# A change to a kernel

A Trainium2 kernel in raw Bass. Each change is traced through the code before it is run; then its result is given, and at the end why.

## The inputs

From the reference program:

~~~python
kernel_name = 'mk_gnn_preln_d1_gnn_r8_646952'
_drawn_inputs = setup_inputs
def setup_inputs(seed: int=0):
    np.random.seed(seed)
    _w = jnp.asarray
    def _rec_inputs():
        import jax
        import jax.numpy as jnp
        _gk = jax.random.key(seed)
        x = -0.000202 + 1 * jax.random.normal(jax.random.fold_in(_gk, 1), (12500, 64), jnp.float32)
        src = jax.random.randint(jax.random.fold_in(_gk, 2), (200000,), 0, 12500, jnp.int32)
        dst = jax.random.randint(jax.random.fold_in(_gk, 3), (200000,), 0, 12500, jnp.int32)
        _o = jnp.argsort(dst, stable=True)
        src = src[_o]
        dst = dst[_o]
        edge_attr_64 = -8.16379e-05 + 0.999858 * jax.random.normal(jax.random.fold_in(_gk, 12), (200000, 64), jnp.float32)
        return (x, src, dst, edge_attr_64)
    x, src, dst, edge_attr_64 = _rec_inputs()
    def _L0_gnn_setup():
        import jax, jax.numpy as jnp
        import numpy as np
        N_NODES = 12500
        N_EDGES = 200000
        IN_SIZE = 64
        OUT_SIZE = 64
        N_HEADS = 2
        NEG_SLOPE = 0.2
        BN_EPS = 1e-05
        key = jax.random.key(seed)
        ks = jax.random.split(key, 8)
        atom = jax.random.normal(ks[0], (N_NODES, IN_SIZE), dtype=jnp.float32)
        bond = jax.random.normal(ks[1], (N_EDGES, IN_SIZE), dtype=jnp.float32)
        W = jax.random.normal(ks[2], (IN_SIZE, OUT_SIZE * N_HEADS), dtype=jnp.float32) * 0.1
        attn_l = jax.random.normal(ks[3], (N_HEADS, OUT_SIZE), dtype=jnp.float32) * 0.1
        attn_r = jax.random.normal(ks[4], (N_HEADS, OUT_SIZE), dtype=jnp.float32) * 0.1
        bn_gamma = jnp.ones((OUT_SIZE,), dtype=jnp.float32)
        bn_beta = jnp.zeros((OUT_SIZE,), dtype=jnp.float32)
        src = jax.random.randint(ks[5], (N_EDGES,), 0, N_NODES, dtype=jnp.int32)
        dst = jax.random.randint(ks[6], (N_EDGES,), 0, N_NODES, dtype=jnp.int32)
        return {'atom': atom, 'bond': bond, 'W': W, 'attn_l': attn_l, 'attn_r': attn_r, 'bn_gamma': bn_gamma, 'bn_beta': bn_beta, 'src': src, 'dst': dst}
    _L0_gnn_all = _L0_gnn_setup()
    _L0_gnn_in = {k: v for k, v in _L0_gnn_all.items() if k in ('W', 'attn_l', 'attn_r', 'bn_gamma', 'bn_beta')}
    del _L0_gnn_all
    return {'x': x, 'src': src, 'dst': dst, 'edge_attr_64': edge_attr_64, 'L0_gnn_W': _L0_gnn_in['W'], 'L0_gnn_attn_l': _L0_gnn_in['attn_l'], 'L0_gnn_attn_r': _L0_gnn_in['attn_r'], 'L0_gnn_bn_gamma': _L0_gnn_in['bn_gamma'], 'L0_gnn_bn_beta': _L0_gnn_in['bn_beta']}
def setup_inputs(seed=0):
    import zlib
    import numpy as np
    out = dict(_drawn_inputs(seed))
    spreads = {'L0_gnn_bn_gamma': (1.0, 0.2), 'L0_gnn_bn_beta': (0.0, 0.1)}
    factors = {}
    for name, (base, spread) in spreads.items():
        noise = np.random.default_rng([zlib.crc32(name.encode()), seed]).standard_normal(out[name].shape)
        drawn = base * np.exp(spread * noise) if base else spread * noise
        out[name] = jnp.asarray(drawn.astype(out[name].dtype))
    for name, factor in factors.items():
        out[name] = (out[name] * factor).astype(out[name].dtype)
    return out
~~~

## The kernel

This version passes the check below. Parts that the changes do not touch are left out, as marked.

~~~python
import concourse.bass as bass
from concourse import mybir
from contextlib import ExitStack
N, E, F, H = 12500, 200000, 64, 2
P = 128
EPP = 2
GROUP = P * EPP
WIN = 32
CG = 16
CT = CG * EPP
NQ = 4
GQ, TQ = CG // NQ, CT // NQ
AHEAD = 8
RAW = 2
CHUNK = CG * GROUP
NCH = -(-E // CHUNK)
NGR = -(-E // GROUP)
NGP = NCH * CG
RP = 112
RG = NGP // RP
assert RP * RG == NGP
FULL = E // GROUP
TAIL = E - FULL * GROUP
assert TAIL % EPP == 0 and FULL + 1 == NGR
EPAD = NGP * GROUP
NACC = N + WIN
NP_, NB = 125, 100
assert NP_ * NB == N
PS = (0, 112, 125)
EW_ROWS = 12512
F1 = F + 1
BIG = 1.0e37
NEG_SLOPE, LN_EPS, BN_EPS = 0.2, 1e-5, 1e-5
BP = 96
GT = 125
SROW = H + H * (F + 1)
assert E % GT == 0 and N % GT == 0
NR = 2
ZBL = NP_ * NR
NZ = N // ZBL
assert NZ * ZBL == N
LAG = 2
ZIN = NZ - 1
def z_upto(c):
    return max(0, min(c - LAG + 1 + 2 * (c == NCH - 1), ZIN))
def gnn_kernel(nc, x, src, dst, ea, W, attn_l, attn_r, gamma, beta, out):
    f32, i32 = mybir.dt.float32, mybir.dt.int32
    ALU, ACT, AX = mybir.AluOpType, mybir.ActivationFunctionType, mybir.AxisListType
    def view(ap, dims, off=0):
        return bass.AP(ap.tensor, ap.offset + off, [list(ap.ap[0])] + [list(d) for d in dims])
    with ExitStack() as ctx:
        def sb(name, shape, dt=f32):
            return ctx.enter_context(nc.sbuf_tensor(name, shape, dt))
        def sem(name):
            return ctx.enter_context(nc.semaphore(name))
        h_tab = nc.dram_tensor("h_tab", (N, F), f32, kind="Internal").ap()
        er_tab = nc.dram_tensor("er_tab", ((EW_ROWS + WIN) * H,), f32, kind="Internal").ap()
        er_win = nc.dram_tensor("er_win", (EW_ROWS, WIN * H), f32, kind="Internal").ap()
        dst_pad = nc.dram_tensor("dst_pad", (EPAD + 2,), i32, kind="Internal").ap()
        state_tab = nc.dram_tensor("state_tab", (N, SROW), f32, kind="Internal").ap()
        acc = sb("acc", [P, H, NACC])
        accf = acc[:, :, :].rearrange("p h n -> p (h n)")
        SLOT = CT * F
        work = sb("work", [P, 2 * SLOT + NZ * NR * F])
        assert NZ * NR * F >= 3 * SLOT
        gat = [view(work[:, :], [[F, CT], [1, F]], i * SLOT) for i in (0, 2)]
        edge = [view(work[:, :], [[F, CT], [1, F]], i * SLOT) for i in (1, 3, 4)]
        assert (NCH - 1) % 2 == 0 and (NCH - 1) % 3 == 0
        xres = view(work[:, :], [[NR * F, NZ], [1, NR * F]], 2 * SLOT)
        zT = view(accf, [[ZBL, NZ], [1, NP_]])
        onehot = sb("onehot", [P, 2, CT, WIN])
        scaled = sb("scaled", [P, CT, H, WIN])
        eT = sb("eT", [P, CG, P])
        ohT = sb("ohT", [P, CG // 2, P])
        srcI = sb("srcI", [P, NGP, EPP], i32)
        rel = sb("rel", [P, NGP, EPP])
        er_bd = sb("er_bd", [P, NGP, EPP, H])
        ident = sb("ident", [P, P])
        ones = sb("ones", [P, P])
        iota_i = sb("iota_i", [P, WIN], i32)
        iota = sb("iota", [P, WIN])
        neg1 = sb("neg1", [1, 1], i32)
        zero1 = sb("zero1", [P, 1])
        wlr = sb("wlr", [P, 2 * H])
        wl2 = sb("wl2", [P, EPP * H])
        wr2 = sb("wr2", [P, EPP * H])
        wb = sb("wb", [P, H, F])
        flag = sb("flag", [P, 1], i32)[BP:BP + 1]
        flag_n = sb("flag_n", [P, 2])[BP:BP + 1]
        wz = sb("wz", [F1, H, F1])
        gb = sb("gb", [P, 2])
        R2 = H * CG
        s_raw = sb("s_raw", [P, H, CG, EPP])
        s_lr = sb("s_lr", [P, H, CG, EPP])
        sdif = sb("sdif", [P, H, CG, EPP])
        p_e = sb("p_e", [P, H, CT])
        drow2_i = sb("drow2_i", [R2, GROUP + 2], i32)
        drow = sb("drow", [R2, GROUP + 2])
        pen = sb("pen", [R2, GROUP + 1])
        pen_first = sb("pen_first", [R2, GROUP])
        pen_last = sb("pen_last", [R2, GROUP])
        fw = sb("fw", [R2, GROUP])
        bw = sb("bw", [R2, GROUP])
        mx = sb("mx", [R2, GROUP])
        link = sb("link", [R2, 2])
        row_ends = (fw[:, GROUP - 1:GROUP], bw[:, 0:1], pen[:, 0:1], link[:, 0:1], pen[:, GROUP:GROUP + 1], link[:, 1:2])
        tail_in = sb("tail_in", [1, H, CG + 1])
        head_in = sb("head_in", [1, H, CG + 1])
        cin = sb("cin", [1, H, CG])
        cout = sb("cout", [1, H, CG])
        cc = sb("cc", [R2, 2])
        fmax = sb("fmax", [1, H, 1])
        fdif = sb("fdif", [1, H])
        fexp = sb("fexp", [1, H])
        rden = sb("rden", [P, NR, H])
        zw = sb("zw", [P, NR, H, F])
        zd = sb("zd", [P, NR, F])
        zn = sb("zn", [P, 2, NR, F])
        zz = sb("zz", [P, NR, F])
        col = sb("col", [P, 6])
        MU, VAR, STD, REC, SCALE, SHIFT = (slice(i, i + 1) for i in range(6))
        zmean = sb("zmean", [P, NR, F])
        zdev = sb("zdev", [P, NR, F])
        TAILC, HEADC, CONNF, LINKF, CONNB, LINKB = range(6)
        xln = view(accf, [[F, NB], [1, F]])
        tln = view(accf, [[F, NB], [1, F]], NB * F)
        o = 2 * NB * F
        srow_i = view(accf, [[GROUP, RG], [1, GROUP]], o).bitcast(i32)
        srow = view(accf, [[GROUP, RG], [1, GROUP]], o + RG * GROUP)
        GW = GROUP + 1
        drw_i = view(accf, [[GW, RG], [1, GW]], o + 2 * RG * GROUP).bitcast(i32)
        drw = view(accf, [[GW, RG], [1, GW]], o + 2 * RG * GROUP + RG * GW)
        erg = view(accf, [[WIN * H, RG], [1, WIN * H]], o + 2 * RG * GROUP + 2 * RG * GW)
        taken = [o + 2 * RG * GROUP + 2 * RG * GW + RG * WIN * H]
        def lend(*dims):
            size = 1
            for d in dims:
                size *= d
            taken[0] += size
            assert taken[0] <= H * NACC
            step_, ap = size, []
            for d in dims:
                step_ //= d
                ap.append([step_, d])
            return view(accf, ap, taken[0] - size)
        padc = lend(EPAD + 1 - E)[0:1].bitcast(i32)
        zrow = lend((EW_ROWS + WIN - N) * H)[0:1]
        Wd, alb, arb, wtmp = (lend(H * F) for _ in range(4))
        wB = lend(H, P)[0:F]
        odd = srow[0:RP]
        odd_n = lend(2)
        ln_a, ln_b, ln_m, er = lend(NB), lend(NB), lend(NB), lend(NB, H)
        quarter = lend(RP, EPP)
        g_mean, g_var = lend(CT), lend(CT)
        g_sq = view(accf, [[F, CT], [1, F]], NB * F + RG * H * P)
        assert RG * H * P + CT * F <= NB * F
        mu = scaled[:, 0, :, :].rearrange("p h w -> p (h w)")
        due = lend(3, NCH - LAG)[BP:BP + 1]
        due_all = lend(NCH - LAG).bitcast(i32)
        due_i = due_all[BP:BP + 1]
        bases = lend(NGP)[BP:BP + 1].bitcast(i32)
        sq0, rows1 = NB * F + RG * H * P, o + 2 * RG * GROUP
        CLEAR = [(taken[0], H * NACC), (0, NB * F), (sq0, rows1), (NB * F, sq0), (rows1, taken[0])]
        given = [0]
        def piece(*dims):
            size = 1
            for d in dims:
                size *= d
            given[0] += size
            assert given[0] <= 2 * SLOT
            step_, ap = size, []
            for d in dims:
                step_ //= d
                ap.append([step_, d])
            return view(work[:, :], ap, given[0] - size)[0:GT]
        g_src, g_dst, g_to, g_row_i = (piece(n).bitcast(i32) for n in (1, 1, 1, GT))
        g_row, g_same, g_apart, g_below, g_tmp = (piece(GT) for _ in range(5))
        g_dstf, g_dup, g_h, g_ea, g_er = piece(1), piece(1), piece(F), piece(F), piece(H)
        g_e, g_prod, g_s, g_diag, g_sb = piece(F1), piece(F), piece(H), piece(H, GT), piece(H, GT)
        g_mx, g_dif, g_ex, g_u = piece(H), piece(2 * H), piece(2 * H), piece(H, F1)
        g_old, g_new, g_init = piece(SROW), piece(SROW), piece(SROW)
        pt = [ctx.enter_context(nc.psum_tensor(f"pt{i}", [P, 512], f32)) for i in range(2)]
        p_s = ctx.enter_context(nc.psum_tensor("p_s", [P, 512], f32))
        p_m = ctx.enter_context(nc.psum_tensor("p_m", [P, 512], f32))
        p_r = ctx.enter_context(nc.psum_tensor("p_r", [P, 512], f32))
        p_q = ctx.enter_context(nc.psum_tensor("p_q", [P, 512], f32))
        po = [ctx.enter_context(nc.psum_tensor(f"po{i}", [P, 512], f32)) for i in range(2)]
        S_ps = p_s[:, 0:CT * H]
        M_ps = p_m[:, 0:CT * H]
        sT_ps = p_r[0:R2, 0:GROUP]
        row_ps = p_r[0:1, GROUP:GROUP + 6 * R2]
        cc_ps = p_r[0:R2, GROUP + 6 * R2:GROUP + 6 * R2 + 2]
        out_banks = [pt[0], pt[1], p_m, p_r, p_q, po[0], po[1]]
        fb_ps = p_m[0:F1, 256:256 + H]
        QS = [(0, 24), (24, 48), (48, 72), (72, 100)]
        TURN = [(b, min(b + 4, NZ)) for b in range(0, NZ, 4)]
        AFF = [(0, 4), (4, 8), (8, 16), (16, 24), (24, 36), (36, NZ)]
        OUT = [(0, 16), (16, 32), (32, 44), (44, NZ)]
        x_in = [sem(f"x_in{i}") for i in range(len(QS))]
        w_in = sem("w_in")
        src0_in = sem("src0_in")
        src_in = sem("src_in")
        dpad_in = sem("dpad_in")
        drw_in = sem("drw_in")
        bases_in = sem("bases_in")
        ea_in = [sem(f"ea_in{i}") for i in range(3)]
        drow_in = sem("drow_in")
        gat_in = [[sem(f"gat_in{q}_{k}") for k in range(NQ)] for q in range(2)]
        htab_in = sem("htab_in")
        ertab_in = sem("ertab_in")
        erwin_in = sem("erwin_in")
        erg_in = sem("erg_in")
        xres_in = sem("xres_in")
        out_in = sem("out_in")
        const_ok = sem("const_ok")
        ident_ok = sem("ident_ok")
        pad_zeroed = sem("pad_zeroed")
        ln_centred = sem("ln_centred")
        ln_squared = sem("ln_squared")
        ln_var = sem("ln_var")
        ln_root = sem("ln_root")
        h_ok = sem("h_ok")
        wr_ok = sem("wr_ok")
        wl_turned = sem("wl_turned")
        src0_rows = sem("src0_rows")
        src_rows = sem("src_rows")
        dst_rows = sem("dst_rows")
        rows_turned = sem("rows_turned")
        srcI0_ok = sem("srcI0_ok")
        srcI_ok = sem("srcI_ok")
        rel_ok = sem("rel_ok")
        hT_made = sem("hT_made")
        hT_ok = sem("hT_ok")
        er_rounds = sem("er_rounds")
        er_ok = sem("er_ok")
        erg_spread = sem("erg_spread")
        raw_var = sem("raw_var")
        raw_root = sem("raw_root")
        odd_ok = sem("odd_ok")
        odd_sum = sem("odd_sum")
        flag_ok = sem("flag_ok")
        lent_free = sem("lent_free")
        acc_zeroed = sem("acc_zeroed")
        v_steps = sem("v_steps")
        e_ok = sem("e_ok")
        onehot_ok = sem("onehot_ok")
        tiles_turned = sem("tiles_turned")
        tiles_ok = sem("tiles_ok")
        scores_made = sem("scores_made")
        scores_ok = sem("scores_ok")
        drow_free = sem("drow_free")
        leaky_ok = sem("leaky_ok")
        scores_turned = sem("scores_turned")
        scans_ok = sem("scans_ok")
        ends_turned = sem("ends_turned")
        carry_ok = sem("carry_ok")
        carry_turned = sem("carry_turned")
        open_diff = sem("open_diff")
        open_exp = sem("open_exp")
        open_all = sem("open_all")
        max_ok = sem("max_ok")
        max_turned = sem("max_turned")
        diff_ok = sem("diff_ok")
        p_ok = sem("p_ok")
        scaled_ok = sem("scaled_ok")
        sums_made = sem("sums_made")
        sums_added = sem("sums_added")
        z_made = sem("z_made")
        z_ok = sem("z_ok")
        zT_made = sem("zT_made")
        zT_ok = sem("zT_ok")
        bn_step = sem("bn_step")
        bn_sum = sem("bn_sum")
        bn_root = sem("bn_root")
        root_warm = sem("root_warm")
        bn_ok = sem("bn_ok")
        z_normed = sem("z_normed")
        z_back = sem("z_back")
        y_ok = sem("y_ok")
        q_init = sem("q_init")
        q_cleared = sem("q_cleared")
        q_src = sem("q_src")
        q_dst = sem("q_dst")
        q_row = sem("q_row")
        q_ea = sem("q_ea")
        q_h = sem("q_h")
        q_er = sem("q_er")
        q_old = sem("q_old")
        q_diag = sem("q_diag")
        q_scores = sem("q_scores")
        q_diff = sem("q_diff")
        q_exp = sem("q_exp")
        q_terms = sem("q_terms")
        q_sum = sem("q_sum")
        q_new = sem("q_new")
        q_stored = sem("q_stored")
        q_free = sem("q_free")
        q_state_in = sem("q_state_in")
        q_state_turned = sem("q_state_turned")
        q_state_ok = sem("q_state_ok")
        q_done = sem("q_done")
        r_steps = sem("r_steps")
        r_made = sem("r_made")
        r_ok = sem("r_ok")
        r_turned = sem("r_turned")
        r_kept = sem("r_kept")
        tln_rep = view(accf, [[1, RG * H * P]], NB * F)
        def base_regs(c, g0, g1):
            return list(nc.values_load_multi_w_load_instructions(
                bases[0:1, c * CG + g0:c * CG + g1], engines=[mybir.EngineType.DVE], min_val=0, max_val=N,
                skip_runtime_bounds_check_because="bases was clamped to [0, N] when it was made")[1])
        def groups_in(c):
            return min(CG, NGR - c * CG)
        def sums_of(c):
            return [(0, 8), (8, groups_in(c))]
        def groups_of(c, k):
            return range(k * GQ, min((k + 1) * GQ, groups_in(c)))
        def gathers_upto(c, k):
            return sum(EPP * len(groups_of(i, k)) for i in range(c % 2, c + 1, 2))
        def bond_dmas(c):
            return 2 if (c + 1) * CHUNK > E else 1
        def bonds_upto(c):
            return sum(bond_dmas(i) for i in range(c % 3, c + 1, 3))
        RB = 512 // (RP * EPP)
        BATCH = [(g, min(RG, g + RB)) for g in range(0, RG, RB)]
        NRT = len(BATCH)
        def columns(t, g0, g1):
            return view(t[:, g0 * RP, :], [[RP * EPP, g1 - g0], [1, EPP], [EPP, RP]])
        def bank_rows(n, sets):
            return pt[n % 2][:, 0:sets * EPP * RP].rearrange("p (g j k) -> p g j k", j=EPP, k=RP)
        def if_flag(eng, which):
            eng.wait_ge(flag_ok, 1)
            r = nc.values_load(flag, engines=[which], min_val=0, max_val=1)
            return eng.If(r != 0)
        def z_bank(b):
            return {NZ - 4: po[0], NZ - 3: po[1], NZ - 1: po[0]}.get(b, p_q)
        assert z_upto(NCH - 2) == NZ - 4
        def z_turned(b):
            return z_bank(b)[:, NR * H * F1:NR * H * F1 + NP_]
        def z_seen(c):
            return list(range(z_upto(c - 2), z_upto(c - 1)))
        HT = [(i, min(i + 4, NB // EPP)) for i in range(0, NB // EPP, 4)]
        HT_OF = [[n for n, (i, _) in enumerate(HT) if b0 <= i * EPP < b1] for b0, b1 in QS]
        assert all(EPP * HT[n][1] <= b1 for ns, (_, b1) in zip(HT_OF, QS) for n in ns)
        def hT(n):
            return view(eT[:, :, :], [[NP_, 4], [1, NP_]], (n % NQ) * 4 * P)
        def ht_bank(n):
            return view(pt[n % 2][:, :], [[NP_, 4], [1, NP_]])
        ENG = mybir.EngineType
        block = ctx.enter_context(nc.Block())
        @block.sync
        def _(sp):
# ... lines 353 to 396 left out
            for p0, p1 in zip(PS, PS[1:]):
                sp.dma_start(er_tab[0:N * H].rearrange("(p b) -> p b", b=NB * H)[p0:p1],
                             er[p0:p1].rearrange("p b h -> p (b h)")).then_inc(ertab_in, 16)
            sp.dma_start(er_tab[N * H:(EW_ROWS + WIN) * H].rearrange("(p e) -> p e", p=1), zrow[:, :]).then_inc(ertab_in, 16)
            sp.wait_ge(ertab_in, 48)
            sp.dma_start(er_win[:, :], bass.AP(er_tab.tensor, 0, [[H, EW_ROWS], [1, WIN * H]])).then_inc(erwin_in, 16)
            for c in range(1, NCH):
                load_chunk(c)
# ... lines 405 to 432 left out
        def _(pool):
            nc.gpsimd.memset(padc[:, :], N).then_inc(const_ok, 1)
            nc.gpsimd.memset(neg1[:, :], -1).then_inc(const_ok, 1)
            nc.gpsimd.memset(ident[:, :], 0.0).then_inc(const_ok, 1)
            nc.gpsimd.iota(iota_i[:, :], [[1, WIN]], base=0, channel_multiplier=0).then_inc(const_ok, 1)
            pool.wait_ge(const_ok, 4)
            nc.gpsimd.affine_select(out=ident[:, :], in_=ident[:, :], compare_op=ALU.not_equal, fill=1.0, base=0,
                                    pattern=[[-1, P]], channel_multiplier=1).then_inc(ident_ok, 1)
            nc.gpsimd.iota(due_all[:, 0:NCH - LAG - 1], [[ZBL, NCH - LAG - 1]], base=ZBL, channel_multiplier=0
                           ).then_inc(const_ok, 1)
            c = NCH - 1
            nc.gpsimd.iota(due_all[:, c - LAG:c - LAG + 1], [[0, 1]], base=ZBL * z_upto(c), channel_multiplier=0
                           ).then_inc(const_ok, 1)
            def gather(c, k):
                q = c % 2
                if c >= 2:
                    pool.wait_ge(e_ok, NQ * (c - 2) + k + 1)
                for g in groups_of(c, k):
                    for j in range(EPP):
                        pool.indirect_dma_start(out=gat[q][:, g * EPP + j, :], out_offset=None,
                                                in_=x if c < RAW else h_tab,
                                                in_offset=bass.IndirectOffsetOnAxis(ap=srcI[:, c * CG + g, j:j + 1], axis=0)
                                                ).then_inc(gat_in[q][k], 16)
# ... lines 456 to 474 left out
                def wait_for(producer, count):
                    pool.wait_ge(producer, count)
                    pool.sem_clear(producer)
# ... lines 478 to 497 left out
        def _(act):
# ... lines 499 to 510 left out
            def square(i):
                b0, b1 = QS[i]
                act.wait_ge(ln_centred, i + 1)
                nc.scalar.activation(xln[0:NP_, b0:b1], tln[0:NP_, b0:b1], ACT.Square).then_inc(ln_squared, 1)
            def root(i):
                b0, b1 = QS[i]
                act.wait_ge(ln_var, i + 1)
                nc.scalar.activation(ln_b[0:NP_, b0:b1], ln_a[0:NP_, b0:b1], ACT.Sqrt).then_inc(ln_root, 1)
            def evacuate(n):
                act.wait_ge(hT_made, n + 1)
                if n >= NQ:
                    act.wait_ge(er_rounds, n - NQ + 1)
                w = HT[n][1] - HT[n][0]
                nc.scalar.activation(hT(n)[:, 0:w, :], ht_bank(n)[:, 0:w, :], ACT.Copy).then_inc(hT_ok, 1)
            def root_of_gathered(c):
                act.wait_ge(raw_var, c + 1)
                nc.scalar.activation(g_var, g_var, ACT.Sqrt).then_inc(raw_root, 1)
# ... lines 528 to 557 left out
            def front(c, k):
                if c:
                    act.wait_ge(scores_made, NQ * (c - 1) + k + 1)
                for dest, n in ((eT[:, GQ * k:GQ * (k + 1), :], GQ), (ohT[:, GQ // 2 * k:GQ // 2 * (k + 1), :], GQ // 2)):
                    n_tr[0] += 1
                    act.wait_ge(tiles_turned, n_tr[0])
                    nc.scalar.activation(dest, pt[(n_tr[0] - 1) % 2][:, 0:n * P].rearrange("p (a b) -> p a b", b=P),
                                         ACT.Copy).then_inc(tiles_ok, 1)
            def z_keep(b, turned, kept):
                act.wait_ge(turned, b + 1)
                nc.scalar.activation(zT[:, b, :], z_turned(b), ACT.Copy).then_inc(kept, 1)
            for k in range(NQ - 1):
                front(0, k)
            for c in range(NCH):
# ... lines 572 to 589 left out
                if c:
                    act.wait_ge(scaled_ok, c)
                nc.scalar.activation(p_e[:, :, :], sdif[:, :, :, :].rearrange("p h g j -> p h (g j)"), ACT.Exp
                                     ).then_inc(p_ok, 1)
                if c + 1 < NCH:
# ... lines 595 to 612 left out
        def _(pe):
            mm = nc.tensor.matmul
            def z_block(b, made, kept):
                before = [a for a in range(b) if z_bank(a) is z_bank(b)]
                if before:
                    pe.wait_ge(kept, before[-1] + 1)
                for r in range(NR):
                    for hd in range(H):
                        c0 = (r * H + hd) * F1
                        m = mm(z_bank(b)[0:NP_, c0:c0 + F1], view(acc[0:F1, hd, 0:1], [[NR, NP_]], b * ZBL + r),
                               wz[:, hd, :], start=True, stop=True)
                m.then_inc(made, 1)
            def z_turn(b, read, turned):
                pe.wait_ge(read, b + 1)
                nc.tensor.transpose(z_turned(b), zn[0:NP_, b % 2].rearrange("p r f -> p (r f)"), ident[0:NP_, 0:NP_]
                                    ).then_inc(turned, 1)
            def copied_out(n):
                if n <= NRT:
                    pe.wait_ge(srcI_ok if n > 1 else srcI0_ok, max(n - 1, 1))
                else:
                    pe.wait_ge(rel_ok, n - NRT)
# ... lines 634 to 648 left out
            def er_of(n):
                pe.wait_ge(hT_ok, n + 1)
                for i in range(*HT[n]):
                    m = mm(p_s[0:NP_, i * EPP * H:(i + 1) * EPP * H], hT(n)[:, i - HT[n][0], :], wr2[:, :],
                           start=True, stop=True)
                m.then_inc(er_rounds, 1)
# ... lines 655 to 675 left out
            pe.wait_ge(odd_ok, 1)
            mm(p_s[:, 0:1], ones[0:RP, :], odd_n[0:RP, 0:1], start=True, stop=True).then_inc(odd_sum, 1)
            pe.wait_ge(erg_spread, 1)
            for g in range(RG):
# ... lines 680 to 687 left out
            def turn(c, k):
                pe.wait_ge(e_ok, NQ * c + k + 1)
                if k == 0:
                    pe.wait_ge(onehot_ok, c + 1)
                oh = onehot[:, c % 2]
                rows = ([edge[c % 3][:, t:t + EPP, :] for t in range(TQ * k, TQ * (k + 1), EPP)],
                        [oh[:, t:t + 4, :] for t in range(TQ * k, TQ * (k + 1), 4)])
# ... lines 695 to 718 left out
            for c in range(NCH):
# ... lines 720 to 763 left out
                for g0, g1 in sums_of(c):
# ... lines 765 to 767 left out
                    for g in range(g0, g1):
                        for j in range(EPP):
                            t = g * EPP + j
                            mm(bank[0:F, (g % 8) * H * WIN:(g % 8 + 1) * H * WIN], edge[c % 3][:, t, :],
                               scaled[:, t, :, :].rearrange("p h w -> p (h w)"), start=(j == 0), stop=(j == EPP - 1))
                    for j in range(EPP):
                        m = mm(bank[F:F1, (g0 % 8) * H * WIN:(g0 % 8 + g1 - g0) * H * WIN], ones[:, 0:1],
                               view(scaled[:, g0 * EPP + j, 0, :], [[EPP * H * WIN, g1 - g0], [1, H * WIN]]),
                               start=(j == 0), stop=(j == EPP - 1))
                    m.then_inc(sums_made, 1)
# ... lines 778 to 785 left out
            with if_flag(pe, ENG.PE):
                with pe.Fori(0, E // GT) as i:
                    pe.wait_ge(q_diag, i + 1)
                    mm(p_s[0:GT, 0:H * GT], ones[0:GT, 0:GT], g_diag.rearrange("p h e -> p (h e)"),
                       start=True, stop=True).then_inc(q_scores, 1)
                    pe.wait_ge(q_terms, i + 1)
                    mm(p_m[0:GT, 0:H * F1], g_same, g_u.rearrange("p h f -> p (h f)"),
                       start=True, stop=True).then_inc(q_sum, 1)
                pe.sem_inc(q_state_turned, 1)
# ... lines 795 to 802 left out
                for b in range(NZ):
                    z_block(b, r_made, r_kept)
                    z_turn(b, r_ok, r_turned)
            every, mean, dev = p_s[:, 0:F], p_s[:, F:F + 1], p_s[:, F + 1:F + 2]
            pairs = zz[0:NP_].rearrange("p r f -> p (r f)")
            pe.wait_ge(bn_step, 1)
# ... lines 809 to 820 left out
        @block.vector
        def _(dve):
            v = nc.vector
            done = [v_steps, 0]
            def step(ins):
                done[1] += 1
                ins.then_inc(done[0], 1)
                dve.wait_ge(done[0], done[1])
            def also(ins):
                done[1] += 1
                ins.then_inc(done[0], 1)
            def signal(s):
                dve.sem_inc(s, 1)
            step(v.memset(srow_i[0:RP, RG - 1, :], 0))
            signal(pad_zeroed)
            step(v.memset(ones[:, :], 1.0))
            dve.wait_ge(src0_in, 16)
            step(v.tensor_copy(srow[0:RP, 0:RB], srow_i[0:RP, 0:RB]))
            signal(src0_rows)
            step(v.memset(zero1[:, :], 0.0))
            step(v.memset(zrow[:, :], 0.0))
            step(v.memset(wl2[:, :], 0.0))
            step(v.memset(wr2[:, :], 0.0))
            step(v.memset(quarter, 0.0))
            for r in range(4):
                step(v.memset(view(quarter[r * WIN:(r + 1) * WIN], [[2 * EPP, RP // 2]], (r // EPP) * EPP + r % EPP), 1.0))
            step(v.memset(wz[:, :, :], 0.0))
            step(v.memset(tail_in[:, :, 0:1], -BIG))
            step(v.memset(head_in[:, :, CG:CG + 1], -BIG))
            dve.wait_ge(rows_turned, 1)
            step(v.tensor_copy(columns(srcI, *BATCH[0]), bank_rows(0, BATCH[0][1])))
            signal(srcI0_ok)
            def make_e(c, k):
                q, t = c % 2, slice(TQ * k, TQ * (k + 1))
                dve.wait_ge(gat_in[q][k], 16 * gathers_upto(c, k))
                if k == 0:
                    dve.wait_ge(ea_in[c % 3], 16 * bonds_upto(c))
                step(v.tensor_tensor(edge[c % 3][:, t], gat[q][:, t], edge[c % 3][:, t], ALU.add))
                signal(e_ok)
            def make_e_raw(c):
                h = gat[c]
                for k in range(NQ):
                    dve.wait_ge(gat_in[c][k], 16 * gathers_upto(c, k))
                per_row = [[1, CT], [0, F]]
                step(v.tensor_reduce(g_mean, h, AX.X, ALU.add))
                step(v.tensor_scalar(g_mean, g_mean, 1.0 / F, None, ALU.mult))
                step(v.tensor_tensor(h, h, view(g_mean, per_row), ALU.subtract))
                step(v.tensor_tensor(g_sq, h, h, ALU.mult))
                step(v.tensor_reduce(g_var, g_sq, AX.X, ALU.add))
                step(v.tensor_scalar(g_var, g_var, 1.0 / F, LN_EPS, ALU.mult, ALU.add))
                signal(raw_var)
                dve.wait_ge(raw_root, c + 1)
                step(v.reciprocal(g_var, g_var))
                step(v.scalar_tensor_tensor(h, h, 0.0, view(g_var, per_row), ALU.max, ALU.mult))
                dve.wait_ge(ea_in[c], 16)
                step(v.tensor_tensor(edge[c], h, edge[c], ALU.add))
                dve.sem_inc(e_ok, NQ)
            def centre(i):
                b0, b1 = QS[i]
                dve.wait_ge(x_in[i], 32)
                step(v.tensor_reduce(ln_a[0:NP_, b0:b1], xln[0:NP_, b0:b1], AX.X, ALU.add))
                step(v.tensor_scalar(ln_m[0:NP_, b0:b1], ln_a[0:NP_, b0:b1], 1.0 / F, None, ALU.mult))
                step(v.tensor_tensor(tln[0:NP_, b0:b1], xln[0:NP_, b0:b1],
                                     view(ln_m[0:NP_, b0:b1], [[1, b1 - b0], [0, F]]), ALU.subtract))
                signal(ln_centred)
            def variance(i):
                b0, b1 = QS[i]
                dve.wait_ge(ln_squared, i + 1)
                step(v.tensor_reduce(ln_a[0:NP_, b0:b1], xln[0:NP_, b0:b1], AX.X, ALU.add))
                step(v.tensor_scalar(ln_a[0:NP_, b0:b1], ln_a[0:NP_, b0:b1], 1.0 / F, LN_EPS, ALU.mult, ALU.add))
                signal(ln_var)
            def normed(i):
                b0, b1 = QS[i]
                dve.wait_ge(ln_root, i + 1)
                step(v.reciprocal(ln_a[0:NP_, b0:b1], ln_b[0:NP_, b0:b1]))
                step(v.scalar_tensor_tensor(xln[0:NP_, b0:b1], tln[0:NP_, b0:b1], 0.0,
                                            view(ln_a[0:NP_, b0:b1], [[1, b1 - b0], [0, F]]), ALU.max, ALU.mult))
                signal(h_ok)
            centre(0)
            centre(1)
            dve.wait_ge(w_in, 16 * (4 + 2 * NR))
            for i, ab in enumerate((alb, arb)):
                step(v.tensor_tensor(wtmp[:, :], Wd[:, :], ab[:, :], ALU.mult))
                step(v.tensor_reduce(wlr[:, i * H:(i + 1) * H], wtmp[:, :].rearrange("p (h d) -> p h d", h=H), AX.X, ALU.add))
            for j in range(EPP):
                step(v.tensor_copy(wl2[j * F:(j + 1) * F, j * H:(j + 1) * H], wlr[j * F:(j + 1) * F, 0:H]))
                step(v.tensor_copy(wr2[j * F:(j + 1) * F, j * H:(j + 1) * H], wlr[j * F:(j + 1) * F, H:2 * H]))
            step(v.tensor_copy(wB[:, :, :], view(wlr[0:F, :], [[1, H], [0, P]])))
            signal(wr_ok)
            variance(0)
            centre(2)
            normed(0)
            variance(1)
            centre(3)
            normed(1)
            variance(2)
            variance(3)
            normed(2)
            normed(3)
            make_e_raw(0)
            for hd in range(H):
                step(v.tensor_copy(wz[0:F, hd, 0:F], Wd[0:F, hd * F:(hd + 1) * F]))
                step(v.memset(wz[F:F1, hd, F:F1], 1.0))
            dve.wait_ge(er_rounds, len(HT))
            step(v.tensor_copy(er[0:NP_].rearrange("p b h -> p (b h)"), p_s[0:NP_, 0:NB * H]))
            signal(er_ok)
            dve.wait_ge(drw_in, 16)
            step(v.tensor_copy(drw[0:RP], drw_i[0:RP]))
            step(v.tensor_copy(ln_a[0:RP, 0:RG], drw[0:RP, :, 0]))
            step(v.tensor_tensor(drw[0:RP], drw[0:RP], view(ln_a[0:RP, 0:RG], [[1, RG], [0, GW]]), ALU.subtract))
            signal(dst_rows)
            dve.wait_ge(wl_turned, 1)
            step(v.tensor_copy(wb[:, :, :], p_q[:, 0:H * F].rearrange("p (i f) -> p i f", f=F)))
            n_rt = NRT
            for g0, g1 in BATCH:
                dve.wait_ge(rows_turned, n_rt + 1)
                step(v.tensor_copy(columns(rel, g0, g1), bank_rows(n_rt, g1 - g0)))
                signal(rel_ok)
                n_rt += 1
            dve.wait_ge(ident_ok, 1)
            step(v.tensor_copy(iota[:, :], iota_i[:, :]))
            def penalties(c):
                dve.wait_ge(drow_in, 32 * (c + 1))
                step(v.tensor_copy(drow[:, :], drow2_i[:, :]))
                signal(drow_free)
                also(v.tensor_tensor(pen[:, :], drow[:, 1:GROUP + 2], drow[:, 0:GROUP + 1], ALU.not_equal))
                own = drow[:, 1:GROUP + 1]
                also(v.tensor_scalar(pen_first[:, :], own, drow[:, 1:2], -BIG, ALU.not_equal, ALU.mult))
                also(v.tensor_scalar(pen_last[:, :], own, drow[:, GROUP:GROUP + 1], -BIG, ALU.not_equal, ALU.mult))
                also(v.tensor_scalar(link[:, 0:1], drow[:, GROUP:GROUP + 1], drow[:, 0:1], -BIG,
                                     ALU.not_equal, ALU.mult))
                step(v.tensor_scalar(link[:, 1:2], drow[:, 1:2], drow[:, GROUP + 1:GROUP + 2], -BIG,
                                     ALU.not_equal, ALU.mult))
                step(v.tensor_scalar(pen[:, :], pen[:, :], -BIG, None, ALU.mult))
            def make_onehot(c):
                q = c % 2
                if c >= 2:
                    dve.wait_ge(scores_made, NQ * (c - 1))
                step(v.tensor_tensor(onehot[:, q, :, :], view(iota[:, :], [[0, CT], [1, WIN]]),
                                     view(rel[:, c * CG, :], [[1, CT], [0, WIN]]), ALU.is_equal))
                signal(onehot_ok)
            make_onehot(0)
            step(v.tensor_tensor(odd, drw[0:RP, :, 1:GW], drw[0:RP, :, 0:GROUP], ALU.is_lt))
            step(v.tensor_reduce(odd_n[0:RP, 0:1], odd, AX.XY, ALU.add))
            step(v.tensor_scalar(odd, drw[0:RP, :, 0:GROUP], float(WIN), None, ALU.is_ge))
            step(v.tensor_reduce(odd_n[0:RP, 1:2], odd, AX.XY, ALU.add))
            step(v.tensor_tensor(odd_n[0:RP, 0:1], odd_n[0:RP, 0:1], odd_n[0:RP, 1:2], ALU.add))
            signal(odd_ok)
            dve.wait_ge(odd_sum, 1)
            step(v.tensor_scalar(flag_n[:, 0:1], p_s[BP:BP + 1, 0:1], 0.0, None, ALU.is_gt))
            dve.wait_ge(bases_in, 16)
            dve.wait_ge(const_ok, 6)
            step(v.tensor_copy(due[:, 0, :], view(bases, [[CG, NCH - LAG]], LAG * CG)))
            step(v.tensor_copy(due[:, 1, :], due_i))
            step(v.tensor_tensor(due[:, 2, :], due[:, 0, :], due[:, 1, :], ALU.is_lt))
            step(v.tensor_reduce(flag_n[:, 1:2], due[:, 2, :], AX.X, ALU.max))
            step(v.tensor_tensor(flag, flag_n[:, 0:1], flag_n[:, 1:2], ALU.max))
            step(v.tensor_scalar(flag_n[:, 0:1], flag, float(N), None, ALU.mult))
            step(v.tensor_scalar(bases, bases, flag_n[:, 0:1], float(N), ALU.max, ALU.min))
            signal(flag_ok)
            penalties(0)
            make_e_raw(1)
            dve.wait_ge(erg_in, 16 * RG)
            for hd in range(H):
                for r in range(4):
                    step(v.tensor_copy(view(tln_rep[0:RP], [[H * P, RG], [1, WIN]], hd * P + r * WIN),
                                       view(erg[0:RP], [[WIN * H, RG], [H, WIN]], hd)))
            signal(erg_spread)
            for g in range(RG):
                dve.wait_ge(rows_turned, n_rt + 1)
                step(v.tensor_tensor(view(er_bd[:, g * RP, 0, :], [[1, H], [EPP * H, RP], [H, EPP]]),
                                     view(pt[n_rt % 2][:, :], [[RP, H], [1, RP], [0, EPP]]),
                                     view(quarter, [[0, H], [EPP, RP], [1, EPP]]), ALU.mult))
                signal(rel_ok)
                n_rt += 1
            dve.wait_ge(htab_in, 32 * len(QS))
            dve.wait_ge(ertab_in, 48)
            signal(lent_free)
            step(v.memset(accf[0:F1, CLEAR[4][0]:CLEAR[4][1]], 0.0))
            step(v.memset(zmean[:, :, :], 0.0))
            step(v.memset(zdev[:, :, :], 0.0))
            def z_block(b, made, read, turned):
                z = z_bank(b)[0:NP_, :]
                n, zb, d = zw[0:NP_], zn[0:NP_, b % 2], zd[0:NP_]
                dve.wait_ge(made, b + 1)
                step(v.tensor_scalar(rden[0:NP_], view(z, [[H * F1, NR], [F1, H]], F), 1e-30, float(H), ALU.max, ALU.mult))
                step(v.reciprocal(rden[0:NP_], rden[0:NP_]))
                step(v.tensor_tensor(n, view(z, [[H * F1, NR], [F1, H], [1, F]]),
                                     view(rden[0:NP_, 0, :], [[H, NR], [1, H], [0, F]]), ALU.mult))
                if b >= 2:
                    dve.wait_ge(turned, b - 1)
                step(v.tensor_tensor(zb, n[:, :, 0, :], n[:, :, 1, :], ALU.add))
                signal(read)
                step(v.tensor_tensor(d, zb, zmean[0:NP_], ALU.subtract))
                step(v.scalar_tensor_tensor(zmean[0:NP_], d, 1.0 / (b + 1), zmean[0:NP_], ALU.mult, ALU.add))
                step(v.tensor_tensor(n[:, :, 0, :], zb, zmean[0:NP_], ALU.subtract))
                step(v.tensor_tensor(d, d, n[:, :, 0, :], ALU.mult))
                step(v.tensor_tensor(zdev[0:NP_], zdev[0:NP_], d, ALU.add))
            def early(c, k):
                if c < AHEAD:
                    if c >= RAW - 1:
                        make_e(c + 1, k)
                elif AHEAD < c < NCH:
                    make_e(c, k)
            for c in range(NCH):
                q = c % 2
                zs = z_seen(c)
                if c == NCH - 1:
                    zs += range(z_upto(c - 1), z_upto(c))
                    while len(zs) > 2:
                        z_block(zs.pop(0), z_made, z_ok, zT_made)
                early(c, NQ - 1)
                if zs:
                    z_block(zs.pop(0), z_made, z_ok, zT_made)
                if c + 1 < NCH:
                    make_onehot(c + 1)
                dve.wait_ge(scores_ok, c + 1)
                step(v.scalar_tensor_tensor(s_lr[:, :, :, :], s_raw[:, :, :, :], NEG_SLOPE, s_raw[:, :, :, :],
                                            ALU.mult, ALU.max))
                signal(leaky_ok)
                base = base_regs(c, 0, 4)
                dve.wait_ge(scores_turned, c + 1)
                also(v.tensor_tensor_scan(fw[:, :], pen[:, 0:GROUP], sT_ps, -BIG, ALU.add, ALU.max))
                step(v.tensor_tensor_scan(view(bw[:, :], [[-1, GROUP]], GROUP - 1),
                                          view(pen[:, :], [[-1, GROUP]], GROUP),
                                          view(sT_ps, [[-1, GROUP]], GROUP - 1), -BIG, ALU.add, ALU.max))
                signal(scans_ok)
                step(v.tensor_tensor(mx[:, :], fw[:, :], bw[:, :], ALU.max))
                early(c + 1, 0)
                dve.wait_ge(ends_turned, c + 1)
                step(v.tensor_copy(fw[0:1, 0:6 * R2], row_ps[:, :]))
                rows = fw[0:1, 0:6 * R2]
                def rw(i, hd):
                    return fw[0:1, i * R2 + hd * CG:i * R2 + (hd + 1) * CG]
                for hd in range(H):
                    also(v.tensor_tensor_scan(tail_in[:, hd, 1:CG + 1], rw(LINKF, hd), rw(TAILC, hd),
                                              tail_in[:, hd, 0:1], ALU.add, ALU.max))
                    (step if hd else also)(v.tensor_tensor_scan(view(head_in[:, hd, :], [[-1, CG]], CG - 1),
                                              view(rw(LINKB, hd), [[-1, CG]], CG - 1),
                                              view(rw(HEADC, hd), [[-1, CG]], CG - 1), -BIG, ALU.add, ALU.max))
                also(v.tensor_tensor(cin[:, :, :], tail_in[:, :, 0:CG],
                                     view(rows, [[CG, H], [1, CG]], CONNF * R2), ALU.add))
                step(v.tensor_tensor(cout[:, :, :], head_in[:, :, 1:CG + 1],
                                     view(rows, [[CG, H], [1, CG]], CONNB * R2), ALU.add))
                signal(carry_ok)
                step(v.tensor_tensor(fmax[:, :, :], cin[:, :, 0:1], head_in[:, :, 0:1], ALU.max))
                step(v.tensor_tensor(fdif[:, :], cin[:, :, 0], fmax[:, :, 0], ALU.subtract))
                signal(open_diff)
                dve.wait_ge(carry_turned, c + 1)
                step(v.tensor_copy(cc[:, :], cc_ps))
                step(v.scalar_tensor_tensor(mx[:, :], pen_first[:, :], cc[:, 0:1], mx[:, :], ALU.add, ALU.max))
                step(v.scalar_tensor_tensor(mx[:, :], pen_last[:, :], cc[:, 1:2], mx[:, :], ALU.add, ALU.max))
                signal(max_ok)
                also(v.tensor_copy(tail_in[:, :, 0:1], tail_in[:, :, CG:CG + 1]))
                base += base_regs(c, 4, 8)
                dve.wait_ge(max_turned, c + 1)
                step(v.tensor_tensor(sdif[:, :, :, :].rearrange("p h g j -> p (h g j)"),
                                     s_lr[:, :, :, :].rearrange("p h g j -> p (h g j)"), M_ps, ALU.subtract))
                signal(diff_ok)
                dve.wait_ge(p_ok, c + 1)
                if c:
                    dve.wait_ge(sums_made, 2 * c)
                step(v.tensor_tensor(scaled[:, :, :, :], view(onehot[:, q, :, :], [[WIN, CT], [0, H], [1, WIN]]),
                                     view(p_e[:, :, :], [[1, CT], [CT, H], [0, WIN]]), ALU.mult))
                signal(scaled_ok)
                base += base_regs(c, 8, CG)
# ... lines 1087 to 1096 left out
                for g in range(sums_of(c)[-1][1]):
                    for i, (g0, _) in enumerate(sums_of(c)):
                        if g == g0:
                            dve.wait_ge(sums_made, 2 * c + i + 1)
                    at = acc[0:F1, :, bass.ds(base[g], WIN)]
                    w0 = (g % 8) * H * WIN
                    step(v.tensor_tensor(at, at, po[g // 8][0:F1, w0:w0 + H * WIN].rearrange("p (h w) -> p h w", h=H),
                                         ALU.add))
                    if g + 1 in [g1 for _, g1 in sums_of(c)]:
# ... lines 1106 to 1110 left out
            with if_flag(dve, ENG.DVE):
                def run(_):
                    dve.drain()
# ... lines 1114 to 1117 left out
                with dve.Fori(0, E // GT) as i:
# ... lines 1119 to 1140 left out
                    dve.wait_ge(q_scores, i + 1)
                    run(v.tensor_tensor(g_sb, p_s[0:GT, 0:H * GT].rearrange("p (h e) -> p h e", h=H),
                                        view(g_apart, [[0, H], [1, GT]]), ALU.add))
                    run(v.tensor_reduce(g_mx, g_sb, AX.X, ALU.max))
# ... lines 1145 to 1155 left out
                    for hd in range(H):
                        c0 = H + hd * F1
                        run(v.scalar_tensor_tensor(g_new[:, c0:c0 + F1], g_old[:, c0:c0 + F1], g_ex[:, H + hd:H + hd + 1],
                                                   p_m[0:GT, hd * F1:(hd + 1) * F1], ALU.mult, ALU.add))
                    signal(q_new)
                signal(q_state_ok)
# ... lines 1162 to 1174 left out
            def over_r(t):
                step(v.tensor_tensor(zz[0:NP_], view(t[0:NP_, 0], [[0, NR], [1, F]]), view(t[0:NP_, 1], [[0, NR], [1, F]]),
                                     ALU.add))
                signal(bn_step)
            over_r(zmean)
            dm = zd[0:NP_]
            dve.wait_ge(bn_sum, 1)
            also(v.tensor_scalar(col[:, MU], p_s[:, F:F + 1], 1.0 / ZBL, None, ALU.mult))
            step(v.tensor_scalar(mu, p_s[:, 0:F], 1.0 / ZBL, None, ALU.mult))
            step(v.tensor_tensor(dm, zmean[0:NP_], view(mu[0:NP_], [[0, NR], [1, F]]), ALU.subtract))
            step(v.tensor_tensor(dm, dm, dm, ALU.mult))
            step(v.scalar_tensor_tensor(zdev[0:NP_], dm, float(NZ), zdev[0:NP_], ALU.mult, ALU.add))
            over_r(zdev)
            dve.wait_ge(bn_sum, 2)
            step(v.tensor_scalar(col[:, VAR], p_s[:, F + 1:F + 2], 1.0 / N, BN_EPS, ALU.mult, ALU.add))
            signal(bn_step)
            dve.wait_ge(bn_root, 1)
# ... lines 1192 to 1203 left out
_INS = ["x", "src", "dst", "edge_attr_64", "L0_gnn_W", "L0_gnn_attn_l", "L0_gnn_attn_r", "L0_gnn_bn_gamma",
        "L0_gnn_bn_beta"]
def kernel(**inputs):
# ... lines 1207 to 1212 left out
    for name in _INS:
        a = _np.ascontiguousarray(inputs[name])
        arrays[f"in_{name}"] = a
        args.append(nc.dram_tensor(f"in_{name}", a.shape, _mybir.dt.from_np(a.dtype), kind="ExternalInput").ap())
    args.append(nc.dram_tensor("out_0", (N, F), _mybir.dt.float32, kind="ExternalOutput").ap())
# ... lines 1218 to 1221 left out
~~~

## The check

Each version is built for the chip and then run in the instruction-level simulator with its race detector on. The run must end, and the outputs must be finite and agree with the reference within bounds. A version can fail by a data race, a semaphore race, a deadlock, NaN or inf, wrong values, a read of memory that it has not written, or a refusal by the build. The simulator fills memory that was never written with NaN and refuses most reads of bytes that still belong to an earlier tile.

## Change 1, to the kernel above

~~~diff
--- before.py
+++ after.py
@@ -78,7 +78,6 @@
         ident = sb("ident", [P, P])
         ones = sb("ones", [P, P])
         iota_i = sb("iota_i", [P, WIN], i32)
-        iota = sb("iota", [P, WIN])
         neg1 = sb("neg1", [1, 1], i32)
         zero1 = sb("zero1", [P, 1])
         wlr = sb("wlr", [P, 2 * H])
@@ -93,7 +92,6 @@
         s_raw = sb("s_raw", [P, H, CG, EPP])
         s_lr = sb("s_lr", [P, H, CG, EPP])
         sdif = sb("sdif", [P, H, CG, EPP])
-        p_e = sb("p_e", [P, H, CT])
         drow2_i = sb("drow2_i", [R2, GROUP + 2], i32)
         drow = sb("drow", [R2, GROUP + 2])
         pen = sb("pen", [R2, GROUP + 1])
@@ -186,7 +184,9 @@
         p_q = ctx.enter_context(nc.psum_tensor("p_q", [P, 512], f32))
         po = [ctx.enter_context(nc.psum_tensor(f"po{i}", [P, 512], f32)) for i in range(2)]
         S_ps = p_s[:, 0:CT * H]
+        iota = p_s[:, 512 - WIN:512]
         M_ps = p_m[:, 0:CT * H]
+        p_e = p_m[:, 2 * CT * H:3 * CT * H].rearrange("p (h t) -> p h t", h=H)
         sT_ps = p_r[0:R2, 0:GROUP]
         row_ps = p_r[0:1, GROUP:GROUP + 6 * R2]
         cc_ps = p_r[0:R2, GROUP + 6 * R2:GROUP + 6 * R2 + 2]
@@ -938,7 +938,7 @@
                 signal(rel_ok)
                 n_rt += 1
             dve.wait_ge(ident_ok, 1)
-            step(v.tensor_copy(iota[:, :], iota_i[:, :]))
+            step(v.tensor_copy(iota, iota_i[:, :]))
             def penalties(c):
                 dve.wait_ge(drow_in, 32 * (c + 1))
                 step(v.tensor_copy(drow[:, :], drow2_i[:, :]))
@@ -956,7 +956,7 @@
                 q = c % 2
                 if c >= 2:
                     dve.wait_ge(scores_made, NQ * (c - 1))
-                step(v.tensor_tensor(onehot[:, q, :, :], view(iota[:, :], [[0, CT], [1, WIN]]),
+                step(v.tensor_tensor(onehot[:, q, :, :], view(iota, [[0, CT], [1, WIN]]),
                                      view(rel[:, c * CG, :], [[1, CT], [0, WIN]]), ALU.is_equal))
                 signal(onehot_ok)
             make_onehot(0)
~~~

### Trace

1. The diff, hunk by hunk.
- Hunk 1 removes the SBUF tensor `iota` [128, 32] fp32.
- Hunk 2 removes the SBUF tensor `p_e` [128, 2, 32] fp32.
- Hunk 3 defines `iota = p_s[:, 480:512]` and `p_e = p_m[:, 128:192]` viewed as [128, 2, 32], since CT*H = 64.
- Hunk 4 makes VectorE's `tensor_copy(iota, iota_i[:, :])` write bank `p_s`.
- Hunk 5 makes `make_onehot` read `iota` from bank `p_s`.
- No semaphore, wait or instruction is added or removed.

2. Columns of `p_s`. `er_of` writes columns `i*4` to `(i+1)*4` for i up to 49, so 0:200. `S_ps` is 0:64, the odd sum 0:1, the fallback matmul 0:250, and `every, mean, dev` 0:66. None reaches 480. The Trainium skill, page PSUM, states that a `first_mm` matmul clears written-bits and leaves the data, so `start=True` does not destroy `iota`.

3. Columns of `p_m`. `M_ps` is 0:64, `fb_ps` 256:258 and `p_e` 128:192, all disjoint. The fallback matmul writes 0:130 and `out_banks` reuses `p_m`, but VectorE reaches both parts only after its chunk loop, where each read of `p_e` is closed by `step`.

4. Legality. The copy into `iota` and the Exp into `p_e` both write fp32, a 4-byte dtype. `make_onehot` takes `iota` from PSUM and `rel` from SBUF. The `scaled` product takes `onehot` from SBUF and `p_e` from PSUM. Each has one PSUM tensor input, so the operands are allowed.

5. First write of `iota`. Can TensorE be writing `p_s` then? VectorE has passed `dve.wait_ge(er_rounds, len(HT))`, with HT holding 13 entries, so every `er_of` group is complete. The next printed TensorE write is `mm(p_s[:, 0:1], ...)` behind `pe.wait_ge(odd_ok, 1)`. `signal(odd_ok)` follows both the copy and `make_onehot(0)`, each closed by `step`. The write and the first read are ordered.

6. Later reads of `iota`. Is `make_onehot(c + 1)` apart from other engines in bank `p_s`? In trip c the order is `early(c, NQ - 1)`, possibly `z_block`, `make_onehot(c + 1)`, and only then `dve.wait_ge(scores_ok, c + 1)`. The only wait inside, with argument c+1, is `scores_made >= 4*c`.
- Trip 0: `make_onehot(1)` has no wait, as 1 < 2.
- Trip 1: `make_onehot(2)` waits for `scores_made >= 4`, which is chunk 0's four rounds.
- Trip 24: `make_onehot(25)` waits for 96, the chunks up to 23.
- NCH = ceil(200000/4096) = 49, so the last call is trip 47, which waits for 188.
In each trip the wait covers chunks before c, never chunk c itself.

7. The lines of `scores` that write `S_ps`, and ScalarE's lines that raise `scores_ok`, are left out. The printed lines fix the timing nevertheless. `turn(c, 3)` waits for `e_ok >= 4c + 4`. In trip 1, `early(1, 3)` runs `make_e(2, 3)`, and chunk 1's edges were signalled long before in `make_e_raw(1)`. TensorE is then free to turn and score chunk 1 while VectorE runs `make_onehot(2)`. In trip 20, `early(20, 3)` is `make_e(20, 3)`, whose `signal(e_ok)` releases the last quarter of chunk 20's scores just before `make_onehot(21)` reads the bank. VectorE signals nothing between that read and its wait on `scores_ok`, except `onehot_ok`, which gates `turn(c + 1, 0)` only.

8. In the passing version `make_onehot` touched SBUF only, so no wait had to separate it from bank `p_s`. Now its read spans all 128 partitions of the bank that holds `S_ps`. The PSUM page warns that two engines on one bank and quadrant collide even at disjoint columns, reads against reads included. The production of chunk c's scores in `S_ps` and their evacuation are unordered with this read, from trip 0 on. This is a bank conflict.

9. `p_e` against `M_ps`. VectorE reads `M_ps` after `max_turned`, completes by `step`, then signals `diff_ok`. The Exp consumes `sdif`; its wait on `diff_ok` is among the lines left out. VectorE reads `p_e` after `p_ok >= c + 1`. The next Exp waits for `scaled_ok >= c`. The next `M_ps` write needs `mx` from `max_ok` of trip c+1, which is signalled after that read. These accesses form a chain.

10. `fb_ps` in the same bank. Its writer and reader are left out, so whether they meet the Exp write or the `scaled` read cannot be settled. It would arise later in trip 0 than the conflict of step 8.

11. Weighing. The build should accept the operands, every read has a writer, and the waits are unchanged, so no deadlock appears. The first fault is the unordered read of `iota` in bank `p_s` against chunk c's score traffic. The risk to this forecast is a detector that compares bytes only, since the columns are disjoint. The expected result is a PSUM bank conflict reported as a data race.

Verdict before the run: it fails with a data race (chance of passing: 17 in 100).

### Result

The version failed with a data race.

~~~text
PsumBankConflict: PSUM bank conflict (core 0): DVE READ(p_s) and the earlier PE WRITE(p_s) both use PSUM bank 2, partitions 0-31, and nothing orders them: the earlier instruction is PE instruction #169 and engine DVE is only synchronized with PE instructions through #145.
Prior Instruction I-7347 :  PE Matmult out=[dt.float32@p_s_set+28:[[512, 128], [1, 4]]] in=[dt.float32@wl2_set:[[4, 128], [1, 4]], dt.float32@eT_set+896:[[2048, 128], [1, 128]]] start_tensor_calc=False stop_tensor_calc=True tile_size=(128, 128) tile_position=(0, 0)  update:S[scores_made]++1
Current Instruction I-14533 : DVE TensorTensor wait:S[v_steps]>=124 out=[dt.float32@onehot_set+1024:[[2048, 128], [1, 1024]]] in=[dt.float32@p_s_set+480:[[512, 128], [0, 32], [1, 32]], dt.float32@rel_set+32:[[1568, 128], [1, 32], [0, 32]]] op=AluOpType.is_equal  update:S[v_steps]++1
~~~

## Trying a fix

Step 8 found it. PE #169 writes chunk 0's score columns 28:32; VectorE, synchronized only through #145, reads `p_s+480` for `onehot_set+1024`, which is `make_onehot(1)`. Repair needs `iota` in a bank idle throughout that read: `p_r`, between `carry_turned` and the next `leaky_ok`.

~~~diff
--- before.py
+++ after.py
@@ -185,5 +185,5 @@
         po = [ctx.enter_context(nc.psum_tensor(f"po{i}", [P, 512], f32)) for i in range(2)]
         S_ps = p_s[:, 0:CT * H]
-        iota = p_s[:, 512 - WIN:512]
+        iota = p_r[:, 512 - WIN:512]
         M_ps = p_m[:, 0:CT * H]
         p_e = p_m[:, 2 * CT * H:3 * CT * H].rearrange("p (h t) -> p h t", h=H)
~~~

In `p_r` the printed views end at column 450, so 480:512 is free. Each `make_onehot(c + 1)` follows the previous trip's `carry_turned` wait and precedes `leaky_ok` for chunk c, which likely gates the next write to `sT_ps`. Both tensors stay in PSUM and no wait changes. The main risk is hidden: the left-out matmul into `fb_ps` may be unordered with the Exp into `p_e`, both in `p_m`. A left-out setup use of `p_r` is a smaller risk. Chance of passing: 62 in 100.

The patched version passed the check.

The run confirms that the build and the simulator accept `iota` in `p_r`; it was not run on a chip. The patch cures the reported pair and gives up no overlap and no part of the change. The forecast's "Each `make_onehot(c + 1)` follows the previous trip's `carry_turned` wait" fails for `make_onehot(1)`, since trip 0 has no previous trip. That `p_r` is idle until `leaky_ok` was a guess at left-out lines. Another idle bank is also not the only repair: a wait that orders the read against the score traffic would remove the pair too.

## Why change 1 failed

The deciding rule is in the Trainium skill, page PSUM: two engines on one bank and quadrant collide even at disjoint columns. Before the change `make_onehot` read `iota` from SBUF and touched no bank, so it needed no wait against the score traffic. A chip would be harmed when the two accesses overlap: status 1004 and mostly wrong reads. The left-out users of `p_r` and `fb_ps` leave the chip unsettled there.

The trace in hindsight. Steps 6 and 8 decided it, and both hold. Steps 7 and 8 leaned on the left-out `scores` lines; the message confirms a TensorE write to `p_s` there. Step 9 leaned on the left-out wait on `diff_ok`, and its count is off by one: the Exp that follows trip c's read of `p_e` belongs to trip c + 1 and waits for `scaled_ok >= c + 1`. The chain it describes stands. The result settles step 11's doubt: for these two engines in PSUM the detector compares banks, not bytes. The patched version keeps `p_e` in `p_m`, so the open doubt of step 10 about `fb_ps` raised no conflict in the simulator. The trace named no second fault.

To carry over. When a tensor moves from SBUF into spare columns of a PSUM bank, list every other engine that touches that bank in the same 32-partition quadrants and check that each new access is ordered against them, first loop trip included; disjoint columns do not protect it.
